# A change to a kernel

A Trainium2 kernel in Tile for eight cores. Each change is traced through the code before it is run; then its result is given, and at the end why.

## The inputs

From the reference program:

~~~python
kernel_name = 'mk_macaron_d1_jaxref_r8_17dc33'
~~~

The reference program's inputs, by name, type and shape, before any split over the cores:

~~~text
L0_attn_x: bfloat16 [8, 512, 128]
L0_attn_W_attn: bfloat16 [384, 128]
L0_attn_W_proj: bfloat16 [128, 128]
L0_attn_lora_attn_A: bfloat16 [128, 64]
L0_attn_lora_attn_B: bfloat16 [64, 384]
L0_attn_lora_proj_A: bfloat16 [128, 64]
L0_attn_lora_proj_B: bfloat16 [64, 128]
L0_attn_bn_gamma: bfloat16 [384]
L0_attn_bn_beta: bfloat16 [384]
L0_ffn_gate_w: bfloat16 [32, 128]
L0_ffn_gate_up_w: bfloat16 [32, 128, 128]
L0_ffn_down_w: bfloat16 [32, 128, 64]
~~~

## The kernel

This version passes the check below.

~~~python
import concourse.bass as bass
import concourse.tile as tile
from concourse import mybir
from concourse.masks import make_identity
F32 = mybir.dt.float32
BF16 = mybir.dt.bfloat16
ALU = mybir.AluOpType
ACT = mybir.ActivationFunctionType
AX = mybir.AxisListType
PSUM = bass.MemoryType.PSUM
EPS = 1e-5
NEG = -1.0e30
def input_shard_spec():
    return {"L0_attn_x": (("core_a", "core_b", "hbm"), None, None)}
def kernel(tc, ins, outs):
    nc = tc.nc
    P = 128
    NT = 4
    x_in = ins["L0_attn_x"]
    out = outs[0]
    groups = [list(range(8))]
    from contextlib import ExitStack
    with ExitStack() as st:
        cst = st.enter_context(tc.sbuf_pool(name="cst", bufs=1))
        wk = st.enter_context(tc.sbuf_pool(name="wk", bufs=1))
        rot = st.enter_context(tc.sbuf_pool(name="rot", bufs=4))
        pg = st.enter_context(tc.tile_pool(name="pg", bufs=2, space=PSUM))
        pu = st.enter_context(tc.tile_pool(name="pu", bufs=2, space=PSUM))
        py = st.enter_context(tc.tile_pool(name="py", bufs=1, space=PSUM))
        pm = st.enter_context(tc.tile_pool(name="pm", bufs=3, space=PSUM))
        x_sb = cst.tile([P, NT, 128], BF16, name="x_sb")
        nc.sync.dma_start(out=x_sb[:], in_=x_in[0].rearrange("(i p) c -> p i c", p=P))
        gate_sb = cst.tile([32, 128], BF16, name="gate_sb")
        nc.scalar.dma_start(out=gate_sb[:], in_=ins["L0_ffn_gate_w"][:, :])
        wgu = cst.tile([P, 2, 16, 128], BF16, name="wgu")
        gu_d = ins["L0_ffn_gate_up_w"]
        for jh in range(2):
            for g in range(2):
                src = gu_d[:, g * 64:(g + 1) * 64, :].rearrange(
                    "e (k j) h -> e k j h", k=4)[:, :, jh * 8:(jh + 1) * 8, :]
                eng = nc.sync if g == 0 else nc.scalar
                eng.dma_start(out=wgu[:, g, jh * 8:(jh + 1) * 8, :], in_=src)
        dwn = cst.tile([P, 32, 64], BF16, name="dwn")
        nc.sync.dma_start(out=dwn[:], in_=ins["L0_ffn_down_w"].rearrange("e h d -> h e d"))
        wat = cst.tile([P, 3, 128], BF16, name="wat")
        nc.scalar.dma_start(out=wat[:], in_=ins["L0_attn_W_attn"].rearrange("(i j) c -> i j c", j=3))
        la = cst.tile([P, 64], BF16, name="la")
        nc.sync.dma_start(out=la[:], in_=ins["L0_attn_lora_attn_A"][:, :])
        lb = cst.tile([64, 384], BF16, name="lb")
        nc.scalar.dma_start(out=lb[:], in_=ins["L0_attn_lora_attn_B"][:, :])
        wpr = cst.tile([P, 128], BF16, name="wpr")
        nc.sync.dma_start(out=wpr[:], in_=ins["L0_attn_W_proj"][:, :])
        pa = cst.tile([P, 64], BF16, name="pa")
        nc.scalar.dma_start(out=pa[:], in_=ins["L0_attn_lora_proj_A"][:, :])
        pb = cst.tile([64, 128], BF16, name="pb")
        nc.sync.dma_start(out=pb[:], in_=ins["L0_attn_lora_proj_B"][:, :])
        gam = cst.tile([P, 3], BF16, name="gam")
        bet = cst.tile([P, 3], BF16, name="bet")
        with nc.allow_non_contiguous_dma("gamma/beta"):
            nc.scalar.dma_start(out=gam[:], in_=ins["L0_attn_bn_gamma"].rearrange("(g p) -> p g", p=P))
            nc.sync.dma_start(out=bet[:], in_=ins["L0_attn_bn_beta"].rearrange("(g p) -> p g", p=P))
        ident = cst.tile([P, 128], BF16, name="ident")
        make_identity(nc, ident[:])
        identf = cst.tile([P, 128], F32, name="identf")
        nc.gpsimd.tensor_copy(identf[:], ident[:])
        mask = cst.tile([P, 128], BF16, name="mask")
        nc.gpsimd.memset(mask[:], 0.0)
        nc.gpsimd.affine_select(out=mask[:], in_=mask[:], pattern=[[-1, 128]],
                                compare_op=ALU.is_ge, fill=NEG, base=0, channel_multiplier=1)
        mhalf = cst.tile([P, NT], F32, name="mhalf")
        nc.gpsimd.memset(mhalf[:], -0.5)
        gateT = cst.tile([P, 32], BF16, name="gateT")
        ps = pm.tile([P, 32], BF16, tag="m")
        nc.tensor.transpose(ps[:], gate_sb[:], ident[:32, :32])
        nc.vector.tensor_copy(gateT[:], ps[:])
        wT = cst.tile([P, 2, 16, 128], BF16, name="wT")
        dT = cst.tile([P, 16, 128], BF16, name="dT")
        k = 0
        for jh in range(2):
            for g in range(2):
                ps = pm.tile([P, 8, 128], BF16, tag="m")
                for j in range(8):
                    nc.tensor.transpose(ps[:, j, :], wgu[:, g, jh * 8 + j, :], ident[:])
                if g == 0:
                    nc.scalar.copy(wT[:, g, jh * 8:(jh + 1) * 8, :], ps[:])
                else:
                    nc.vector.tensor_copy(wT[:, g, jh * 8:(jh + 1) * 8, :], ps[:])
        dwv = dwn[:].rearrange("h e (k j) -> h j (e k)", k=4)
        for jh in range(2):
            ps = pm.tile([P, 8, 128], BF16, tag="m")
            for j in range(8):
                nc.tensor.transpose(ps[:, j, :], dwv[:, jh * 8 + j, :], ident[:])
            nc.any.tensor_copy(dT[:, jh * 8:(jh + 1) * 8, :], ps[:])
        laT = cst.tile([64, 128], BF16, name="laT")
        ps = pm.tile([64, 128], BF16, tag="m")
        nc.tensor.transpose(ps[:], la[:], ident[:])
        nc.vector.tensor_copy(laT[:], ps[:])
        ps = pm.tile([P, 384], F32, tag="m")
        nc.tensor.matmul(ps[:], laT[:], lb[:], start=True, stop=True)
        wm = cst.tile([P, 3, 128], BF16, name="wm")
        nc.vector.tensor_tensor(wm[:].rearrange("p j c -> p (j c)"), ps[:],
                                wat[:].rearrange("p j c -> p (j c)"), op=ALU.add)
        wmT = cst.tile([P, 128, 3], BF16, name="wmT")
        ps = pm.tile([P, 3, 128], BF16, tag="m")
        for j in range(3):
            nc.tensor.transpose(ps[:, j, :], wm[:, j, :], ident[:])
        nc.vector.tensor_copy(wmT[:].rearrange("p i j -> p j i"), ps[:])
        wmTf = wmT[:].rearrange("p i j -> p (i j)")
        paT = cst.tile([64, 128], BF16, name="paT")
        ps = pm.tile([64, 128], BF16, tag="m")
        nc.tensor.transpose(ps[:], pa[:], ident[:])
        nc.vector.tensor_copy(paT[:], ps[:])
        ps = pm.tile([P, 128], F32, tag="m")
        nc.tensor.matmul(ps[:], wpr[:], ident[:], start=True, stop=False)
        nc.tensor.matmul(ps[:], pb[:], paT[:], start=False, stop=True)
        wmpT = cst.tile([P, 128], BF16, name="wmpT")
        nc.vector.tensor_copy(wmpT[:], ps[:])
        ps = pm.tile([P, 128], F32, tag="m")
        nc.tensor.matmul(ps[:], wpr[:], wmpT[:], start=True, stop=True)
        wcT = cst.tile([P, 128], BF16, name="wcT")
        nc.vector.tensor_copy(wcT[:], ps[:])
        def layernorm_T(src, nm):
            st6 = wk.tile([P, NT, 6], F32, name="st6" + nm)
            mv = wk.tile([P, NT, 2], F32, name="mv" + nm)
            ve = wk.tile([P, NT], F32, name="ve" + nm)
            rs = wk.tile([P, NT], F32, name="rs" + nm)
            z = wk.tile([P, NT, 128], BF16, name="z" + nm)
            zT = wk.tile([P, NT, 128], BF16, name="zT" + nm)
            for i in range(NT):
                nc.vector.bn_stats(out=st6[:, i, :], in_=src[:, i, :])
            for i in range(NT):
                nc.vector.bn_aggr(out=mv[:, i, :], in_=st6[:, i, :])
            nc.vector.tensor_scalar_add(ve[:], mv[:, :, 1], EPS)
            nc.gpsimd.tensor_tensor(rs[:], ve[:], mhalf[:], op=ALU.pow)
            pz = pm.tile([P, NT, 128], BF16, tag="m")
            for i in range(NT):
                nc.vector.tensor_scalar(z[:, i, :], src[:, i, :], mv[:, i, 0:1], rs[:, i:i + 1],
                                        op0=ALU.subtract, op1=ALU.mult)
                nc.tensor.transpose(pz[:, i, :], z[:, i, :], ident[:])
            nc.vector.tensor_copy(zT[:], pz[:])
            return zT
        def ffn(src, nm):
            zT = layernorm_T(src, nm)
            zTf = zT[:].rearrange("p i t -> p (i t)")
            pl = pm.tile([P, NT, 32], F32, tag="m")
            for i in range(NT):
                nc.tensor.matmul(pl[:, i, :], zT[:, i, :], gateT[:], start=True, stop=True)
            lg = wk.tile([P, NT, 32], F32, name="lg" + nm)
            nc.vector.tensor_copy(lg[:], pl[:])
            m8 = wk.tile([P, NT, 8], F32, name="m8" + nm)
            rep = wk.tile([P, NT, 32], F32, name="rep" + nm)
            for i in range(NT):
                nc.vector.max(out=m8[:, i, :], in_=lg[:, i, :])
                nc.vector.match_replace(out=rep[:, i, :], in_to_replace=m8[:, i, :],
                                        in_values=lg[:, i, :], imm_value=NEG)
            ex = wk.tile([P, NT, 32], F32, name="ex" + nm)
            nc.vector.tensor_tensor(lg[:], lg[:], m8[:, :, 0:1].to_broadcast([P, NT, 32]), op=ALU.subtract)
            nc.scalar.activation(ex[:], lg[:], ACT.Exp)
            nc.vector.scalar_tensor_tensor(ex[:], rep[:], 0.1 * NEG, ex[:], op0=ALU.is_lt, op1=ALU.mult)
            sm = wk.tile([P, NT], F32, name="sm" + nm)
            nc.vector.tensor_reduce(out=sm[:], in_=ex[:], axis=AX.X, op=ALU.add)
            nc.vector.tensor_scalar_mul(sm[:], sm[:], 2.0)
            rc = wk.tile([P, NT], F32, name="rc" + nm)
            nc.vector.reciprocal(rc[:], sm[:])
            cb = wk.tile([P, NT, 32], BF16, name="cb" + nm)
            nc.vector.tensor_tensor(cb[:], ex[:], rc[:].unsqueeze(2).to_broadcast([P, NT, 32]), op=ALU.mult)
            cbx = wk.tile([P, NT, 32, 4], BF16, name="cbx" + nm)
            nc.vector.tensor_copy(cbx[:], cb[:].unsqueeze(3).to_broadcast([P, NT, 32, 4]))
            pw = pm.tile([P, NT, 128], BF16, tag="m")
            for i in range(NT):
                nc.tensor.transpose(pw[:, i, :], cbx[:, i, :, :].rearrange("p e k -> p (e k)"), ident[:])
            wbc = wk.tile([P, 512], BF16, name="wbc" + nm)
            nc.vector.tensor_copy(wbc[:], pw[:].rearrange("p i t -> p (i t)"))
            y = py.tile([P, NT, 128], F32, tag="y")
            for j in range(16):
                g = pg.tile([P, 512], F32, tag="g")
                u = pu.tile([P, 512], F32, tag="u")
                nc.tensor.matmul(g[:], wT[:, 0, j, :], zTf, start=True, stop=True)
                nc.tensor.matmul(u[:], wT[:, 1, j, :], zTf, start=True, stop=True)
                s = rot.tile([P, 512], BF16, tag="s")
                nc.scalar.activation(s[:], g[:], ACT.Silu)
                t = rot.tile([P, 512], BF16, tag="t")
                nc.vector.tensor_tensor(t[:], s[:], u[:], op=ALU.mult)
                h = rot.tile([P, 512], BF16, tag="h")
                nc.vector.tensor_tensor(h[:], t[:], wbc[:], op=ALU.mult)
                for i in range(NT):
                    nc.tensor.matmul(y[:, i, :], h[:, i * 128:(i + 1) * 128], dT[:, j, :],
                                     start=(j == 0 and i == 0), stop=(j == 15), skip_group_check=True)
            return y
        y1 = ffn(x_sb, "a")
        x1 = wk.tile([P, NT, 128], F32, name="x1")
        nc.vector.tensor_tensor(x1[:], x_sb[:], y1[:], op=ALU.add)
        zT = layernorm_T(x1, "b")
        zTf = zT[:].rearrange("p i t -> p (i t)")
        stats = wk.tile([P, 6], F32, name="stats")
        xkv = wk.tile([P, 2, 512], BF16, name="xkv")
        pq = []
        for c in range(3):
            ps = pm.tile([P, 512], F32, tag="m")
            nc.tensor.matmul(ps[:], wmTf[:, c * 128:(c + 1) * 128], zTf, start=True, stop=True)
            pq.append(ps)
            st6 = wk.tile([P, 6], F32, name=f"bst{c}")
            mv = wk.tile([P, 2], F32, name=f"bmv{c}")
            nc.vector.bn_stats(out=st6[:], in_=ps[:])
            nc.vector.bn_aggr(out=mv[:], in_=st6[:])
            nc.vector.tensor_copy(stats[:, c:c + 1], mv[:, 0:1])
            nc.vector.scalar_tensor_tensor(stats[:, 3 + c:4 + c], mv[:, 0:1], mv[:, 0:1], mv[:, 1:2],
                                           op0=ALU.mult, op1=ALU.add)
            if c > 0:
                nc.scalar.copy(xkv[:, c - 1, :], ps[:])
        xq = wk.tile([P, 512], F32, name="xq")
        nc.scalar.copy(xq[:], pq[0][:])
        pst = pm.tile([6, 128], F32, tag="m")
        nc.tensor.transpose(pst[:], stats[:], identf[:])
        mine = wk.tile([6, 128], F32, name="mine")
        nc.vector.tensor_copy(mine[:], pst[:])
        every = wk.tile([6, 8, 128], F32, name="every")
        with tc.collective(replica_groups=groups, shared_outs=[every[:]], sems=1) as cc:
            (recv,) = cc.sems
            inc = cc.remote_dma_broadcast_einops(every[:], mine[:], remote_sem=recv, repeat="R p f -> S p R f")
            cc.wait_inc(recv, inc, acquire=[every[:]])
        pst = pm.tile([P, 6], F32, tag="m")
        for r in range(8):
            nc.tensor.matmul(pst[:], every[:, r, :], identf[:6, :6], start=(r == 0), stop=(r == 7))
        gs = wk.tile([P, 6], F32, name="gs")
        nc.vector.tensor_scalar_mul(gs[:], pst[:], 0.125)
        msq = wk.tile([P, 3], F32, name="msq")
        nc.vector.tensor_tensor(msq[:], gs[:, 0:3], gs[:, 0:3], op=ALU.mult)
        var = wk.tile([P, 3], F32, name="var")
        nc.vector.tensor_tensor(var[:], gs[:, 3:6], msq[:], op=ALU.subtract)
        nc.vector.tensor_scalar(var[:], var[:], 0.0, EPS, op0=ALU.max, op1=ALU.add)
        rstd = wk.tile([P, 3], F32, name="rstd")
        nc.gpsimd.tensor_tensor(rstd[:], var[:], mhalf[:, 0:3], op=ALU.pow)
        av = wk.tile([P, 3], F32, name="av")
        nc.vector.tensor_tensor(av[:], rstd[:], gam[:], op=ALU.mult)
        bv = wk.tile([P, 3], F32, name="bv")
        nc.vector.tensor_tensor(bv[:], gs[:, 0:3], av[:], op=ALU.mult)
        nc.vector.tensor_tensor(bv[:], bet[:], bv[:], op=ALU.subtract)
        ak = wk.tile([P, 1], F32, name="ak")
        nc.vector.tensor_scalar_mul(ak[:], av[:, 1:2], float(128 ** -0.5))
        qs = wk.tile([P, 2], F32, name="qs")
        nc.vector.tensor_scalar(qs[:, 0:1], av[:, 0:1], ak[:], None, op0=ALU.mult)
        nc.vector.tensor_scalar(qs[:, 1:2], bv[:, 0:1], ak[:], None, op0=ALU.mult)
        qe = wk.tile([P, 512], BF16, name="qe")
        nc.vector.tensor_scalar(qe[:], xq[:], qs[:, 0:1], qs[:, 1:2], op0=ALU.mult, op1=ALU.add)
        wca = wk.tile([P, 128], BF16, name="wca")
        nc.vector.tensor_scalar(wca[:], wcT[:], av[:, 2:3], None, op0=ALU.mult)
        vp = wk.tile([P, NT, 130], BF16, name="vp")
        nc.gpsimd.memset(vp[:, :, 128:129], 1.0)
        ps = pm.tile([P, NT, 128], F32, tag="m")
        for i in range(NT):
            nc.tensor.matmul(ps[:, i, :], xkv[:, 1, i * 128:(i + 1) * 128], wca[:], start=True, stop=True)
        nc.vector.tensor_copy(vp[:, :, 0:128], ps[:])
        bvb = wk.tile([P, 128], BF16, name="bvb")
        nc.vector.tensor_copy(bvb[:], bv[:, 2:3].to_broadcast([P, 128]))
        ps = pm.tile([P, 128], F32, tag="m")
        nc.tensor.matmul(ps[:], bvb[:], wcT[:], start=True, stop=True)
        x1b = wk.tile([P, NT, 128], F32, name="x1b")
        nc.vector.tensor_tensor(x1b[:], x1[:], ps[:].unsqueeze(1).to_broadcast([P, NT, 128]), op=ALU.add)
        x2 = wk.tile([P, NT, 128], F32, name="x2")
        for i in range(NT):
            n = (i + 1) * 128
            ss = pg.tile([P, 512], F32, tag="g")
            nc.tensor.matmul(ss[:, :n], qe[:, i * 128:(i + 1) * 128], xkv[:, 0, :n], start=True, stop=False)
            nc.tensor.matmul(ss[:, n - 128:n], ident[:], mask[:], start=False, stop=True)
            nm = rot.tile([P, 1], F32, tag="nm")
            nc.vector.tensor_reduce(out=nm[:], in_=ss[:, :n], axis=AX.X, op=ALU.max)
            nc.vector.tensor_scalar_mul(nm[:], nm[:], -1.0)
            p = rot.tile([P, 512], BF16, tag="p")
            nc.scalar.activation(p[:, :n], ss[:, :n], ACT.Exp, bias=nm[:])
            pp = pu.tile([P, 512], BF16, tag="u")
            for b in range(i + 1):
                nc.tensor.transpose(pp[:, b * 128:(b + 1) * 128], p[:, b * 128:(b + 1) * 128], ident[:])
            pT = rot.tile([P, 512], BF16, tag="pT")
            nc.vector.tensor_copy(pT[:, :n], pp[:, :n])
            po = pm.tile([P, 130], F32, tag="m")
            for b in range(i + 1):
                nc.tensor.matmul(po[:, :129], pT[:, b * 128:(b + 1) * 128], vp[:, b, :129],
                                 start=(b == 0), stop=(b == i))
            ri = rot.tile([P, 1], F32, tag="ri")
            nc.vector.reciprocal(ri[:], po[:, 128:129])
            nc.vector.scalar_tensor_tensor(x2[:, i, :], po[:, 0:128], ri[:], x1b[:, i, :],
                                           op0=ALU.mult, op1=ALU.add)
        y2 = ffn(x2, "c")
        res = wk.tile([P, 512], BF16, name="res")
        nc.vector.tensor_tensor(res[:], x2[:].rearrange("p i c -> p (i c)"),
                                y2[:].rearrange("p i c -> p (i c)"), op=ALU.add)
        allr = wk.tile([P, 8, 512], BF16, name="allr")
        with tc.collective(replica_groups=groups, shared_outs=[allr[:]], sems=1) as cc:
            (recv,) = cc.sems
            inc = cc.remote_dma_broadcast_einops(allr[:], res[:], remote_sem=recv, repeat="R p f -> S p R f")
            cc.wait_inc(recv, inc, acquire=[allr[:]])
        nc.sync.dma_start(out=out.rearrange("r (i p) c -> p r i c", p=P),
                          in_=allr[:].rearrange("p r (i c) -> p r i c", i=NT))
~~~

## The check

Each version is built for the chip and then run in the instruction-level simulator with its race detector on. The run must end, and the outputs must be finite and agree with the reference within bounds. A version can fail by a data race, a semaphore race, a deadlock, NaN or inf, wrong values, a read of memory that it has not written, or a refusal by the build. The simulator fills memory that was never written with NaN and refuses most reads of bytes that still belong to an earlier tile. Tile gives a tile its slot at its first write; tiles of one tag take their slots in the order in which the code first writes them, while other ready work may be reordered; a deadlock over slots is found when the kernel is built. The race detector takes semaphore waits and drains, with what follows from them, as order. Queue order serves between TensorE's matmuls and transposes, except in the row-tile case below; on another engine it does not order a compute instruction's write after an earlier compute instruction's read, whatever the distance. It also counts as data races, when nothing orders them, two engines on one PSUM bank and 32-partition quadrant, reads included; two matmuls from different row tiles of one tiling mode into one bank and quadrant; and two Pool instructions in which different Q7 cores both read or both write the same 16 partitions, the cores being counted from each operand's start partition. A wait on an engine's compute instruction covers its earlier compute instructions. Most reads of SBUF or PSUM bytes last written under another tensor's name are refused, padding included.

## Change 1, to the kernel above

~~~diff
--- before.py
+++ after.py
@@ -10,12 +10,11 @@
 PSUM = bass.MemoryType.PSUM
 EPS = 1e-5
 NEG = -1.0e30
+P = 128
 def input_shard_spec():
     return {"L0_attn_x": (("core_a", "core_b", "hbm"), None, None)}
 def kernel(tc, ins, outs):
     nc = tc.nc
-    P = 128
-    NT = 4
     x_in = ins["L0_attn_x"]
     out = outs[0]
     groups = [list(range(8))]
@@ -23,13 +22,14 @@
     with ExitStack() as st:
         cst = st.enter_context(tc.sbuf_pool(name="cst", bufs=1))
         wk = st.enter_context(tc.sbuf_pool(name="wk", bufs=1))
-        rot = st.enter_context(tc.sbuf_pool(name="rot", bufs=4))
+        rot = st.enter_context(tc.sbuf_pool(name="rot", bufs=8))
         pg = st.enter_context(tc.tile_pool(name="pg", bufs=2, space=PSUM))
         pu = st.enter_context(tc.tile_pool(name="pu", bufs=2, space=PSUM))
-        py = st.enter_context(tc.tile_pool(name="py", bufs=1, space=PSUM))
-        pm = st.enter_context(tc.tile_pool(name="pm", bufs=3, space=PSUM))
-        x_sb = cst.tile([P, NT, 128], BF16, name="x_sb")
-        nc.sync.dma_start(out=x_sb[:], in_=x_in[0].rearrange("(i p) c -> p i c", p=P))
+        py = st.enter_context(tc.tile_pool(name="py", bufs=2, space=PSUM))
+        pm = st.enter_context(tc.tile_pool(name="pm", bufs=2, space=PSUM))
+        x_sb = cst.tile([P, 2, 2, 128], BF16, name="x_sb")
+        nc.sync.dma_start(out=x_sb[:].rearrange("p h i c -> p h (i c)"),
+                          in_=x_in[0].rearrange("(h p i) c -> p h (i c)", h=2, i=2))
         gate_sb = cst.tile([32, 128], BF16, name="gate_sb")
         nc.scalar.dma_start(out=gate_sb[:], in_=ins["L0_ffn_gate_w"][:, :])
         wgu = cst.tile([P, 2, 16, 128], BF16, name="wgu")
@@ -43,252 +43,362 @@
         dwn = cst.tile([P, 32, 64], BF16, name="dwn")
         nc.sync.dma_start(out=dwn[:], in_=ins["L0_ffn_down_w"].rearrange("e h d -> h e d"))
         wat = cst.tile([P, 3, 128], BF16, name="wat")
-        nc.scalar.dma_start(out=wat[:], in_=ins["L0_attn_W_attn"].rearrange("(i j) c -> i j c", j=3))
+        nc.sync.dma_start(out=wat[:], in_=ins["L0_attn_W_attn"].rearrange("(i j) c -> i j c", j=3))
         la = cst.tile([P, 64], BF16, name="la")
         nc.sync.dma_start(out=la[:], in_=ins["L0_attn_lora_attn_A"][:, :])
         lb = cst.tile([64, 384], BF16, name="lb")
-        nc.scalar.dma_start(out=lb[:], in_=ins["L0_attn_lora_attn_B"][:, :])
+        nc.sync.dma_start(out=lb[:], in_=ins["L0_attn_lora_attn_B"][:, :])
         wpr = cst.tile([P, 128], BF16, name="wpr")
         nc.sync.dma_start(out=wpr[:], in_=ins["L0_attn_W_proj"][:, :])
         pa = cst.tile([P, 64], BF16, name="pa")
-        nc.scalar.dma_start(out=pa[:], in_=ins["L0_attn_lora_proj_A"][:, :])
+        nc.sync.dma_start(out=pa[:], in_=ins["L0_attn_lora_proj_A"][:, :])
         pb = cst.tile([64, 128], BF16, name="pb")
         nc.sync.dma_start(out=pb[:], in_=ins["L0_attn_lora_proj_B"][:, :])
         gam = cst.tile([P, 3], BF16, name="gam")
         bet = cst.tile([P, 3], BF16, name="bet")
         with nc.allow_non_contiguous_dma("gamma/beta"):
-            nc.scalar.dma_start(out=gam[:], in_=ins["L0_attn_bn_gamma"].rearrange("(g p) -> p g", p=P))
+            nc.sync.dma_start(out=gam[:], in_=ins["L0_attn_bn_gamma"].rearrange("(g p) -> p g", p=P))
             nc.sync.dma_start(out=bet[:], in_=ins["L0_attn_bn_beta"].rearrange("(g p) -> p g", p=P))
         ident = cst.tile([P, 128], BF16, name="ident")
         make_identity(nc, ident[:])
+        epsb = cst.tile([P, 1], F32, name="epsb")
+        nc.gpsimd.memset(epsb[:], EPS)
+        mhalf = cst.tile([P, 4], F32, name="mhalf")
+        nc.gpsimd.memset(mhalf[:], -0.5)
         identf = cst.tile([P, 128], F32, name="identf")
         nc.gpsimd.tensor_copy(identf[:], ident[:])
-        mask = cst.tile([P, 128], BF16, name="mask")
-        nc.gpsimd.memset(mask[:], 0.0)
-        nc.gpsimd.affine_select(out=mask[:], in_=mask[:], pattern=[[-1, 128]],
-                                compare_op=ALU.is_ge, fill=NEG, base=0, channel_multiplier=1)
-        mhalf = cst.tile([P, NT], F32, name="mhalf")
-        nc.gpsimd.memset(mhalf[:], -0.5)
+        msk = cst.tile([P, 2, 2, 128], BF16, name="msk")
+        nc.gpsimd.memset(msk[:], 0.0)
+        for i in range(2):
+            for k in range(2):
+                nc.gpsimd.affine_select(out=msk[:, i, k, :], in_=msk[:, i, k, :], pattern=[[-1, 128]],
+                                        compare_op=ALU.is_ge, fill=NEG, base=(0 if k <= i else -1),
+                                        channel_multiplier=1)
+        wT = cst.tile([P, 2, 16, 128], BF16, name="wT")
+        dT = cst.tile([P, 16, 128], BF16, name="dT")
+        dwv = dwn[:].rearrange("h e (k j) -> h j (e k)", k=4)
+        def prep_w(q):
+            for g in range(2):
+                pool, tag = (pg, "g") if g == 0 else (pu, "u")
+                if q >= 2:
+                    pool, tag = pm, "m"
+                ps = pool.tile([P, 4, 128], BF16, tag=tag)
+                for j in range(4):
+                    nc.tensor.transpose(ps[:, j, :], wgu[:, g, q * 4 + j, :], ident[:])
+                if g == 0:
+                    nc.scalar.copy(wT[:, g, q * 4:(q + 1) * 4, :], ps[:])
+                else:
+                    nc.vector.tensor_copy(wT[:, g, q * 4:(q + 1) * 4, :], ps[:])
+        def prep_d(q):
+            ps = pm.tile([P, 8, 128], BF16, tag="m")
+            for j in range(8):
+                nc.tensor.transpose(ps[:, j, :], dwv[:, q * 8 + j, :], ident[:])
+            nc.scalar.copy(dT[:, q * 8:(q + 1) * 8, :], ps[:])
+        def ln_stats(src, n, nm):
+            st6 = wk.tile([P, n, 6], F32, name="st6" + nm)
+            mv = wk.tile([P, n, 2], F32, name="mv" + nm)
+            for i in range(n):
+                nc.vector.bn_stats(out=st6[:, i, :], in_=src[i])
+            for i in range(n):
+                nc.vector.bn_aggr(out=mv[:, i, :], in_=st6[:, i, :])
+            return mv
+        def ln_rstd(mv, n, nm, on_act):
+            rs = wk.tile([P, n], F32, name="rs" + nm)
+            nmr = wk.tile([P, n], F32, name="nmr" + nm)
+            if on_act:
+                lv = wk.tile([P, n], F32, name="lv" + nm)
+                nc.scalar.activation(lv[:], mv[:, :, 1], ACT.Ln, bias=epsb[:])
+                nc.scalar.activation(rs[:], lv[:], ACT.Exp, scale=-0.5)
+            else:
+                ve = wk.tile([P, n], F32, name="ve" + nm)
+                nc.vector.tensor_scalar_add(ve[:], mv[:, :, 1], EPS)
+                nc.gpsimd.tensor_tensor(rs[:], ve[:], mhalf[:, :n], op=ALU.pow)
+            nc.vector.scalar_tensor_tensor(nmr[:], mv[:, :, 0], -1.0, rs[:], op0=ALU.mult, op1=ALU.mult)
+            return rs, nmr
+        def ln_apply(src, mv, rs, nmr, o, zT, nm):
+            z = wk.tile([P, 2, 128], BF16, name="z" + nm)
+            pz = pm.tile([P, 2, 128], BF16, tag="m")
+            for i in range(2):
+                k = o + i
+                if i == 0:
+                    nc.vector.tensor_scalar(z[:, i, :], src[k], mv[:, k, 0:1], rs[:, k:k + 1],
+                                            op0=ALU.subtract, op1=ALU.mult)
+                else:
+                    nc.scalar.activation(z[:, i, :], src[k], ACT.Identity, bias=nmr[:, k:k + 1],
+                                         scale=rs[:, k:k + 1])
+                nc.tensor.transpose(pz[:, i, :], z[:, i, :], ident[:])
+            nc.vector.tensor_copy(zT, pz[:].rearrange("p i t -> p (i t)"))
         gateT = cst.tile([P, 32], BF16, name="gateT")
+        def router(zT, nm):
+            pl = pm.tile([P, 2, 32], F32, tag="m")
+            for i in range(2):
+                nc.tensor.matmul(pl[:, i, :], zT[:, i * 128:(i + 1) * 128], gateT[:], start=True, stop=True)
+            m8 = wk.tile([P, 2, 8], F32, name="m8" + nm)
+            rep = wk.tile([P, 2, 32], F32, name="rep" + nm)
+            lg = wk.tile([P, 2, 32], F32, name="lg" + nm)
+            nc.vector.tensor_copy(lg[:], pl[:])
+            for i in range(2):
+                nc.vector.max(out=m8[:, i, :], in_=lg[:, i, :])
+            for i in range(2):
+                nc.vector.match_replace(out=rep[:, i, :], in_to_replace=m8[:, i, :],
+                                        in_values=lg[:, i, :], imm_value=NEG)
+            nc.vector.tensor_tensor(lg[:], lg[:], m8[:, :, 0:1].to_broadcast([P, 2, 32]), op=ALU.subtract)
+            th = wk.tile([P, 2, 32], F32, name="th" + nm)
+            nc.scalar.activation(th[:], lg[:], ACT.Tanh, scale=0.5)
+            dn = wk.tile([P, 2, 32], F32, name="dn" + nm)
+            nc.vector.tensor_scalar(dn[:], th[:], -1.0, 1.0, op0=ALU.mult, op1=ALU.add)
+            nc.vector.reciprocal(dn[:], dn[:])
+            ex = wk.tile([P, 2, 32], F32, name="ex" + nm)
+            nc.vector.scalar_tensor_tensor(ex[:], th[:], 1.0, dn[:], op0=ALU.add, op1=ALU.mult)
+            nc.vector.scalar_tensor_tensor(ex[:], rep[:], 0.1 * NEG, ex[:], op0=ALU.is_lt, op1=ALU.mult)
+            sm = wk.tile([P, 2], F32, name="sm" + nm)
+            nc.vector.tensor_reduce(out=sm[:], in_=ex[:], axis=AX.X, op=ALU.add)
+            nc.vector.tensor_scalar_mul(sm[:], sm[:], 2.0)
+            nc.vector.reciprocal(sm[:], sm[:])
+            cb = wk.tile([P, 2, 32], BF16, name="cb" + nm)
+            nc.vector.tensor_tensor(cb[:], ex[:], sm[:].unsqueeze(2).to_broadcast([P, 2, 32]), op=ALU.mult)
+            cbx = wk.tile([P, 2, 32, 4], BF16, name="cbx" + nm)
+            nc.gpsimd.tensor_copy(cbx[:], cb[:].unsqueeze(3).to_broadcast([P, 2, 32, 4]))
+            pw = pm.tile([P, 2, 128], BF16, tag="m")
+            for i in range(2):
+                nc.tensor.transpose(pw[:, i, :], cbx[:, i, :, :].rearrange("p e k -> p (e k)"), ident[:])
+            wbc = wk.tile([P, 256], BF16, name="wbc" + nm)
+            nc.vector.tensor_copy(wbc[:], pw[:].rearrange("p i t -> p (i t)"))
+            return wbc
+        def ffn_front(jj, zT, act_u):
+            g = pg.tile([P, 2, 256], F32, tag="g")
+            u = pu.tile([P, 2, 256], F32, tag="u")
+            for b in range(2):
+                nc.tensor.matmul(g[:, b, :], wT[:, 0, 2 * jj + b, :], zT, start=True, stop=True)
+            for b in range(2):
+                nc.tensor.matmul(u[:, b, :], wT[:, 1, 2 * jj + b, :], zT, start=True, stop=True)
+            s = rot.tile([P, 2, 256], BF16, tag="s")
+            nc.scalar.activation(s[:], g[:], ACT.Silu)
+            t = rot.tile([P, 2, 256], BF16, tag="t")
+            if act_u:
+                ub = rot.tile([P, 2, 256], BF16, tag="ub")
+                nc.scalar.copy(ub[:], u[:])
+                nc.vector.tensor_tensor(t[:], s[:], ub[:], op=ALU.mult)
+            else:
+                nc.vector.tensor_tensor(t[:], s[:], u[:], op=ALU.mult)
+            return t
+        def ffn_back(jj, t, wbc, y, started, pool_h):
+            h = rot.tile([P, 2, 256], BF16, tag="h")
+            eng = nc.gpsimd if pool_h else nc.vector
+            eng.tensor_tensor(h[:], t[:], wbc[:].unsqueeze(1).to_broadcast([P, 2, 256]), op=ALU.mult)
+            for b in range(2):
+                for i in range(2):
+                    nc.tensor.matmul(y[:, i, :], h[:, b, i * 128:(i + 1) * 128], dT[:, 2 * jj + b, :],
+                                     start=(not started and jj == 0 and b == 0 and i == 0),
+                                     stop=(jj == 7 and b == 1), skip_group_check=True)
+        POOL_H = (0, 2, 4, 6)
+        ACT_U = (2, 5)
+        x_t = [x_sb[:, 0, 0, :], x_sb[:, 0, 1, :], x_sb[:, 1, 0, :], x_sb[:, 1, 1, :]]
+        mv = ln_stats(x_t, 4, "a")
+        rs, nmr = ln_rstd(mv, 4, "a", True)
         ps = pm.tile([P, 32], BF16, tag="m")
         nc.tensor.transpose(ps[:], gate_sb[:], ident[:32, :32])
         nc.vector.tensor_copy(gateT[:], ps[:])
-        wT = cst.tile([P, 2, 16, 128], BF16, name="wT")
-        dT = cst.tile([P, 16, 128], BF16, name="dT")
-        k = 0
-        for jh in range(2):
-            for g in range(2):
-                ps = pm.tile([P, 8, 128], BF16, tag="m")
-                for j in range(8):
-                    nc.tensor.transpose(ps[:, j, :], wgu[:, g, jh * 8 + j, :], ident[:])
-                if g == 0:
-                    nc.scalar.copy(wT[:, g, jh * 8:(jh + 1) * 8, :], ps[:])
+        prep_w(0)
+        zTa = [wk.tile([P, 256], BF16, name=f"zTa{h}") for h in range(2)]
+        ln_apply(x_t, mv, rs, nmr, 0, zTa[0][:], "a0")
+        ln_apply(x_t, mv, rs, nmr, 2, zTa[1][:], "a1")
+        prep_w(1)
+        ys = [py.tile([P, 2, 128], F32, tag="y", name=f"y1_{h}") for h in range(2)]
+        for h in range(2):
+            nc.tensor.matmul(ys[h][:].rearrange("p i c -> p (i c)"), ident[:],
+                             x_sb[:, h].rearrange("p i c -> p (i c)"),
+                             start=True, stop=False, skip_group_check=True)
+        wb = [None, None]
+        LAG = 2
+        def ffn_loop(zT, wsel, y, started, hooks):
+            ts = []
+            for jj in range(8 + LAG):
+                if jj < 8:
+                    ts.append(ffn_front(jj, zT, jj in ACT_U))
+                if jj in hooks:
+                    hooks[jj]()
+                if jj >= LAG:
+                    ffn_back(jj - LAG, ts[jj - LAG], wb[wsel], y, started, (jj - LAG) in POOL_H)
+        def set_wb(i, zT, nm):
+            wb[i] = router(zT, nm)
+        ffn_loop(zTa[0][:], 0, ys[0], True, {
+            0: lambda: set_wb(0, zTa[0], "a0"),
+            1: lambda: (prep_w(2), prep_d(0)),
+            3: lambda: prep_w(3),
+            4: lambda: prep_d(1),
+            6: lambda: set_wb(1, zTa[1], "a1")})
+        wm = cst.tile([P, 3, 128], BF16, name="wm")
+        wmT = cst.tile([P, 128, 3], BF16, name="wmT")
+        wcT = cst.tile([P, 128], BF16, name="wcT")
+        wmTf = wmT[:].rearrange("p i j -> p (i j)")
+        def prep_attn():
+            laT = cst.tile([64, 128], BF16, name="laT")
+            ps = pm.tile([64, 128], BF16, tag="m")
+            nc.tensor.transpose(ps[:], la[:], ident[:])
+            nc.scalar.copy(laT[:], ps[:])
+            ps = pm.tile([P, 384], F32, tag="m")
+            nc.tensor.matmul(ps[:], ident[:], wat[:].rearrange("p j c -> p (j c)"), start=True, stop=False)
+            nc.tensor.matmul(ps[:], laT[:], lb[:], start=False, stop=True)
+            nc.scalar.copy(wm[:].rearrange("p j c -> p (j c)"), ps[:])
+            ps = pm.tile([P, 3, 128], BF16, tag="m")
+            for j in range(3):
+                nc.tensor.transpose(ps[:, j, :], wm[:, j, :], ident[:])
+            nc.scalar.copy(wmT[:].rearrange("p i j -> p j i"), ps[:])
+        def prep_proj():
+            paT = cst.tile([64, 128], BF16, name="paT")
+            ps = pm.tile([64, 128], BF16, tag="m")
+            nc.tensor.transpose(ps[:], pa[:], ident[:])
+            nc.vector.tensor_copy(paT[:], ps[:])
+            ps = pm.tile([P, 128], F32, tag="m")
+            nc.tensor.matmul(ps[:], wpr[:], ident[:], start=True, stop=False)
+            nc.tensor.matmul(ps[:], pb[:], paT[:], start=False, stop=True)
+            wmpT = cst.tile([P, 128], BF16, name="wmpT")
+            nc.vector.tensor_copy(wmpT[:], ps[:])
+            ps = pm.tile([P, 128], F32, tag="m")
+            nc.tensor.matmul(ps[:], wpr[:], wmpT[:], start=True, stop=True)
+            nc.vector.tensor_copy(wcT[:], ps[:])
+        xq = wk.tile([P, 512], F32, name="xq")
+        xkv = wk.tile([P, 2, 512], BF16, name="xkv")
+        bst = wk.tile([P, 3, 2, 6], F32, name="bst")
+        zTb = wk.tile([P, 2, 256], BF16, name="zTb")
+        def qkv(h):
+            src = [ys[h][:, 0, :], ys[h][:, 1, :]]
+            mv = ln_stats(src, 2, f"b{h}")
+            rs, nmr = ln_rstd(mv, 2, f"b{h}", False)
+            ln_apply(src, mv, rs, nmr, 0, zTb[:, h, :], f"b{h}")
+            for c in range(3):
+                if h == 0:
+                    ps = pm.tile([P, 256], F32, tag="m")
                 else:
-                    nc.vector.tensor_copy(wT[:, g, jh * 8:(jh + 1) * 8, :], ps[:])
-        dwv = dwn[:].rearrange("h e (k j) -> h j (e k)", k=4)
-        for jh in range(2):
-            ps = pm.tile([P, 8, 128], BF16, tag="m")
-            for j in range(8):
-                nc.tensor.transpose(ps[:, j, :], dwv[:, jh * 8 + j, :], ident[:])
-            nc.any.tensor_copy(dT[:, jh * 8:(jh + 1) * 8, :], ps[:])
-        laT = cst.tile([64, 128], BF16, name="laT")
-        ps = pm.tile([64, 128], BF16, tag="m")
-        nc.tensor.transpose(ps[:], la[:], ident[:])
-        nc.vector.tensor_copy(laT[:], ps[:])
-        ps = pm.tile([P, 384], F32, tag="m")
-        nc.tensor.matmul(ps[:], laT[:], lb[:], start=True, stop=True)
-        wm = cst.tile([P, 3, 128], BF16, name="wm")
-        nc.vector.tensor_tensor(wm[:].rearrange("p j c -> p (j c)"), ps[:],
-                                wat[:].rearrange("p j c -> p (j c)"), op=ALU.add)
-        wmT = cst.tile([P, 128, 3], BF16, name="wmT")
-        ps = pm.tile([P, 3, 128], BF16, tag="m")
-        for j in range(3):
-            nc.tensor.transpose(ps[:, j, :], wm[:, j, :], ident[:])
-        nc.vector.tensor_copy(wmT[:].rearrange("p i j -> p j i"), ps[:])
-        wmTf = wmT[:].rearrange("p i j -> p (i j)")
-        paT = cst.tile([64, 128], BF16, name="paT")
-        ps = pm.tile([64, 128], BF16, tag="m")
-        nc.tensor.transpose(ps[:], pa[:], ident[:])
-        nc.vector.tensor_copy(paT[:], ps[:])
-        ps = pm.tile([P, 128], F32, tag="m")
-        nc.tensor.matmul(ps[:], wpr[:], ident[:], start=True, stop=False)
-        nc.tensor.matmul(ps[:], pb[:], paT[:], start=False, stop=True)
-        wmpT = cst.tile([P, 128], BF16, name="wmpT")
-        nc.vector.tensor_copy(wmpT[:], ps[:])
-        ps = pm.tile([P, 128], F32, tag="m")
-        nc.tensor.matmul(ps[:], wpr[:], wmpT[:], start=True, stop=True)
-        wcT = cst.tile([P, 128], BF16, name="wcT")
-        nc.vector.tensor_copy(wcT[:], ps[:])
-        def layernorm_T(src, nm):
-            st6 = wk.tile([P, NT, 6], F32, name="st6" + nm)
-            mv = wk.tile([P, NT, 2], F32, name="mv" + nm)
-            ve = wk.tile([P, NT], F32, name="ve" + nm)
-            rs = wk.tile([P, NT], F32, name="rs" + nm)
-            z = wk.tile([P, NT, 128], BF16, name="z" + nm)
-            zT = wk.tile([P, NT, 128], BF16, name="zT" + nm)
-            for i in range(NT):
-                nc.vector.bn_stats(out=st6[:, i, :], in_=src[:, i, :])
-            for i in range(NT):
-                nc.vector.bn_aggr(out=mv[:, i, :], in_=st6[:, i, :])
-            nc.vector.tensor_scalar_add(ve[:], mv[:, :, 1], EPS)
-            nc.gpsimd.tensor_tensor(rs[:], ve[:], mhalf[:], op=ALU.pow)
-            pz = pm.tile([P, NT, 128], BF16, tag="m")
-            for i in range(NT):
-                nc.vector.tensor_scalar(z[:, i, :], src[:, i, :], mv[:, i, 0:1], rs[:, i:i + 1],
-                                        op0=ALU.subtract, op1=ALU.mult)
-                nc.tensor.transpose(pz[:, i, :], z[:, i, :], ident[:])
-            nc.vector.tensor_copy(zT[:], pz[:])
-            return zT
-        def ffn(src, nm):
-            zT = layernorm_T(src, nm)
-            zTf = zT[:].rearrange("p i t -> p (i t)")
-            pl = pm.tile([P, NT, 32], F32, tag="m")
-            for i in range(NT):
-                nc.tensor.matmul(pl[:, i, :], zT[:, i, :], gateT[:], start=True, stop=True)
-            lg = wk.tile([P, NT, 32], F32, name="lg" + nm)
-            nc.vector.tensor_copy(lg[:], pl[:])
-            m8 = wk.tile([P, NT, 8], F32, name="m8" + nm)
-            rep = wk.tile([P, NT, 32], F32, name="rep" + nm)
-            for i in range(NT):
-                nc.vector.max(out=m8[:, i, :], in_=lg[:, i, :])
-                nc.vector.match_replace(out=rep[:, i, :], in_to_replace=m8[:, i, :],
-                                        in_values=lg[:, i, :], imm_value=NEG)
-            ex = wk.tile([P, NT, 32], F32, name="ex" + nm)
-            nc.vector.tensor_tensor(lg[:], lg[:], m8[:, :, 0:1].to_broadcast([P, NT, 32]), op=ALU.subtract)
-            nc.scalar.activation(ex[:], lg[:], ACT.Exp)
-            nc.vector.scalar_tensor_tensor(ex[:], rep[:], 0.1 * NEG, ex[:], op0=ALU.is_lt, op1=ALU.mult)
-            sm = wk.tile([P, NT], F32, name="sm" + nm)
-            nc.vector.tensor_reduce(out=sm[:], in_=ex[:], axis=AX.X, op=ALU.add)
-            nc.vector.tensor_scalar_mul(sm[:], sm[:], 2.0)
-            rc = wk.tile([P, NT], F32, name="rc" + nm)
-            nc.vector.reciprocal(rc[:], sm[:])
-            cb = wk.tile([P, NT, 32], BF16, name="cb" + nm)
-            nc.vector.tensor_tensor(cb[:], ex[:], rc[:].unsqueeze(2).to_broadcast([P, NT, 32]), op=ALU.mult)
-            cbx = wk.tile([P, NT, 32, 4], BF16, name="cbx" + nm)
-            nc.vector.tensor_copy(cbx[:], cb[:].unsqueeze(3).to_broadcast([P, NT, 32, 4]))
-            pw = pm.tile([P, NT, 128], BF16, tag="m")
-            for i in range(NT):
-                nc.tensor.transpose(pw[:, i, :], cbx[:, i, :, :].rearrange("p e k -> p (e k)"), ident[:])
-            wbc = wk.tile([P, 512], BF16, name="wbc" + nm)
-            nc.vector.tensor_copy(wbc[:], pw[:].rearrange("p i t -> p (i t)"))
-            y = py.tile([P, NT, 128], F32, tag="y")
-            for j in range(16):
-                g = pg.tile([P, 512], F32, tag="g")
-                u = pu.tile([P, 512], F32, tag="u")
-                nc.tensor.matmul(g[:], wT[:, 0, j, :], zTf, start=True, stop=True)
-                nc.tensor.matmul(u[:], wT[:, 1, j, :], zTf, start=True, stop=True)
-                s = rot.tile([P, 512], BF16, tag="s")
-                nc.scalar.activation(s[:], g[:], ACT.Silu)
-                t = rot.tile([P, 512], BF16, tag="t")
-                nc.vector.tensor_tensor(t[:], s[:], u[:], op=ALU.mult)
-                h = rot.tile([P, 512], BF16, tag="h")
-                nc.vector.tensor_tensor(h[:], t[:], wbc[:], op=ALU.mult)
-                for i in range(NT):
-                    nc.tensor.matmul(y[:, i, :], h[:, i * 128:(i + 1) * 128], dT[:, j, :],
-                                     start=(j == 0 and i == 0), stop=(j == 15), skip_group_check=True)
-            return y
-        y1 = ffn(x_sb, "a")
-        x1 = wk.tile([P, NT, 128], F32, name="x1")
-        nc.vector.tensor_tensor(x1[:], x_sb[:], y1[:], op=ALU.add)
-        zT = layernorm_T(x1, "b")
-        zTf = zT[:].rearrange("p i t -> p (i t)")
-        stats = wk.tile([P, 6], F32, name="stats")
-        xkv = wk.tile([P, 2, 512], BF16, name="xkv")
-        pq = []
+                    pool, tag = ((pg, "g"), (pg, "g"), (pu, "u"))[c]
+                    ps = pool.tile([P, 256], F32, tag=tag)
+                nc.tensor.matmul(ps[:], wmTf[:, c * 128:(c + 1) * 128], zTb[:, h, :], start=True, stop=True)
+                nc.vector.bn_stats(out=bst[:, c, h, :], in_=ps[:])
+                if c == 0:
+                    nc.scalar.copy(xq[:, h * 256:(h + 1) * 256], ps[:])
+                else:
+                    nc.scalar.copy(xkv[:, c - 1, h * 256:(h + 1) * 256], ps[:])
+        ffn_loop(zTa[1][:], 1, ys[1], True, {0: prep_attn, 2: lambda: qkv(0), 4: prep_proj})
+        qkv(1)
+        stats = wk.tile([P, 9], F32, name="stats")
         for c in range(3):
-            ps = pm.tile([P, 512], F32, tag="m")
-            nc.tensor.matmul(ps[:], wmTf[:, c * 128:(c + 1) * 128], zTf, start=True, stop=True)
-            pq.append(ps)
-            st6 = wk.tile([P, 6], F32, name=f"bst{c}")
-            mv = wk.tile([P, 2], F32, name=f"bmv{c}")
-            nc.vector.bn_stats(out=st6[:], in_=ps[:])
-            nc.vector.bn_aggr(out=mv[:], in_=st6[:])
-            nc.vector.tensor_copy(stats[:, c:c + 1], mv[:, 0:1])
-            nc.vector.scalar_tensor_tensor(stats[:, 3 + c:4 + c], mv[:, 0:1], mv[:, 0:1], mv[:, 1:2],
-                                           op0=ALU.mult, op1=ALU.add)
-            if c > 0:
-                nc.scalar.copy(xkv[:, c - 1, :], ps[:])
-        xq = wk.tile([P, 512], F32, name="xq")
-        nc.scalar.copy(xq[:], pq[0][:])
-        pst = pm.tile([6, 128], F32, tag="m")
+            nc.vector.bn_aggr(out=stats[:, 2 * c:2 * c + 2], in_=bst[:, c].rearrange("p h s -> p (h s)"))
+        nc.vector.tensor_tensor(stats[:, 6:9], stats[:, 0:6:2], stats[:, 0:6:2], op=ALU.mult)
+        sel9 = cst.tile([72, 9], F32, name="sel9")
+        nc.vector.tensor_reduce(out=sel9[:], in_=identf[:72, :72].rearrange("p (r s) -> p s r", s=9),
+                                axis=AX.X, op=ALU.add)
+        sel = cst.tile([72, 6], F32, name="sel")
+        nc.vector.tensor_scalar_mul(sel[:, 0:3], sel9[:, 0:6:2], 0.125)
+        nc.vector.tensor_tensor(sel[:, 3:6], sel9[:, 1:6:2], sel9[:, 6:9], op=ALU.add)
+        nc.vector.tensor_scalar_mul(sel[:, 3:6], sel[:, 3:6], 0.125)
+        pst = pm.tile([9, 128], F32, tag="m")
         nc.tensor.transpose(pst[:], stats[:], identf[:])
-        mine = wk.tile([6, 128], F32, name="mine")
+        mine = wk.tile([9, 128], F32, name="mine")
         nc.vector.tensor_copy(mine[:], pst[:])
-        every = wk.tile([6, 8, 128], F32, name="every")
+        every = wk.tile([72, 128], F32, name="every")
         with tc.collective(replica_groups=groups, shared_outs=[every[:]], sems=1) as cc:
             (recv,) = cc.sems
-            inc = cc.remote_dma_broadcast_einops(every[:], mine[:], remote_sem=recv, repeat="R p f -> S p R f")
+            inc = cc.remote_dma_broadcast_einops(every[:], mine[:], remote_sem=recv, repeat="R p f -> S (R p) f")
             cc.wait_inc(recv, inc, acquire=[every[:]])
         pst = pm.tile([P, 6], F32, tag="m")
-        for r in range(8):
-            nc.tensor.matmul(pst[:], every[:, r, :], identf[:6, :6], start=(r == 0), stop=(r == 7))
+        nc.tensor.matmul(pst[:], every[:], sel[:], start=True, stop=True)
         gs = wk.tile([P, 6], F32, name="gs")
-        nc.vector.tensor_scalar_mul(gs[:], pst[:], 0.125)
+        nc.vector.tensor_copy(gs[:], pst[:])
         msq = wk.tile([P, 3], F32, name="msq")
         nc.vector.tensor_tensor(msq[:], gs[:, 0:3], gs[:, 0:3], op=ALU.mult)
         var = wk.tile([P, 3], F32, name="var")
         nc.vector.tensor_tensor(var[:], gs[:, 3:6], msq[:], op=ALU.subtract)
-        nc.vector.tensor_scalar(var[:], var[:], 0.0, EPS, op0=ALU.max, op1=ALU.add)
+        nc.vector.tensor_scalar_max(var[:], var[:], 0.0)
         rstd = wk.tile([P, 3], F32, name="rstd")
-        nc.gpsimd.tensor_tensor(rstd[:], var[:], mhalf[:, 0:3], op=ALU.pow)
+        nc.scalar.activation(var[:], var[:], ACT.Ln, bias=epsb[:])
+        nc.scalar.activation(rstd[:], var[:], ACT.Exp, scale=-0.5)
+        gsc = cst.tile([P, 3], F32, name="gsc")
+        nc.gpsimd.tensor_copy(gsc[:], gam[:])
+        nc.gpsimd.tensor_scalar_mul(gsc[:, 1:2], gsc[:, 1:2], float(128 ** -0.5))
+        betf = cst.tile([P, 3], F32, name="betf")
+        nc.gpsimd.tensor_copy(betf[:], bet[:])
         av = wk.tile([P, 3], F32, name="av")
-        nc.vector.tensor_tensor(av[:], rstd[:], gam[:], op=ALU.mult)
-        bv = wk.tile([P, 3], F32, name="bv")
-        nc.vector.tensor_tensor(bv[:], gs[:, 0:3], av[:], op=ALU.mult)
-        nc.vector.tensor_tensor(bv[:], bet[:], bv[:], op=ALU.subtract)
-        ak = wk.tile([P, 1], F32, name="ak")
-        nc.vector.tensor_scalar_mul(ak[:], av[:, 1:2], float(128 ** -0.5))
-        qs = wk.tile([P, 2], F32, name="qs")
-        nc.vector.tensor_scalar(qs[:, 0:1], av[:, 0:1], ak[:], None, op0=ALU.mult)
-        nc.vector.tensor_scalar(qs[:, 1:2], bv[:, 0:1], ak[:], None, op0=ALU.mult)
+        nc.vector.tensor_tensor(av[:], rstd[:], gsc[:], op=ALU.mult)
+        qa = wk.tile([P, 1], F32, name="qa")
+        nc.vector.tensor_tensor(qa[:], av[:, 0:1], av[:, 1:2], op=ALU.mult)
+        qb = wk.tile([P, 1], F32, name="qb")
+        nc.vector.tensor_tensor(qb[:], betf[:, 0:1], av[:, 1:2], op=ALU.mult)
+        qn = wk.tile([P, 1], F32, name="qn")
+        nc.vector.scalar_tensor_tensor(qn[:], gs[:, 0:1], qa[:], qb[:], op0=ALU.mult, op1=ALU.subtract)
         qe = wk.tile([P, 512], BF16, name="qe")
-        nc.vector.tensor_scalar(qe[:], xq[:], qs[:, 0:1], qs[:, 1:2], op0=ALU.mult, op1=ALU.add)
+        for h in range(2):
+            nc.vector.tensor_scalar(qe[:, h * 256:(h + 1) * 256], xq[:, h * 256:(h + 1) * 256],
+                                    qa[:], qn[:], op0=ALU.mult, op1=ALU.subtract)
         wca = wk.tile([P, 128], BF16, name="wca")
         nc.vector.tensor_scalar(wca[:], wcT[:], av[:, 2:3], None, op0=ALU.mult)
-        vp = wk.tile([P, NT, 130], BF16, name="vp")
+        vp = wk.tile([P, 4, 130], BF16, name="vp")
         nc.gpsimd.memset(vp[:, :, 128:129], 1.0)
-        ps = pm.tile([P, NT, 128], F32, tag="m")
-        for i in range(NT):
-            nc.tensor.matmul(ps[:, i, :], xkv[:, 1, i * 128:(i + 1) * 128], wca[:], start=True, stop=True)
-        nc.vector.tensor_copy(vp[:, :, 0:128], ps[:])
+        pv = pm.tile([P, 4, 128], F32, tag="m")
+        for i in range(4):
+            nc.tensor.matmul(pv[:, i, :], xkv[:, 1, i * 128:(i + 1) * 128], wca[:], start=True, stop=True)
+        for h in range(2):
+            nc.scalar.copy(vp[:, 2 * h:2 * h + 2, 0:128], pv[:, 2 * h:2 * h + 2, :])
+        x1b = wk.tile([P, 4, 128], F32, name="x1b")
+        bv = wk.tile([P, 1], F32, name="bv")
+        nc.vector.scalar_tensor_tensor(bv[:], gs[:, 2:3], av[:, 2:3], betf[:, 2:3], op0=ALU.mult, op1=ALU.subtract)
         bvb = wk.tile([P, 128], BF16, name="bvb")
-        nc.vector.tensor_copy(bvb[:], bv[:, 2:3].to_broadcast([P, 128]))
-        ps = pm.tile([P, 128], F32, tag="m")
-        nc.tensor.matmul(ps[:], bvb[:], wcT[:], start=True, stop=True)
-        x1b = wk.tile([P, NT, 128], F32, name="x1b")
-        nc.vector.tensor_tensor(x1b[:], x1[:], ps[:].unsqueeze(1).to_broadcast([P, NT, 128]), op=ALU.add)
-        x2 = wk.tile([P, NT, 128], F32, name="x2")
-        for i in range(NT):
-            n = (i + 1) * 128
+        nc.vector.tensor_scalar(bvb[:], bv[:].to_broadcast([P, 128]), -1.0, None, op0=ALU.mult)
+        for h in range(2):
+            nc.tensor.matmul(ys[h][:], bvb[:], wcT[:].unsqueeze(1).to_broadcast([P, 2, 128]),
+                             start=False, stop=True, skip_group_check=True)
+            nc.scalar.copy(x1b[:, 2 * h:2 * h + 2, :], ys[h][:])
+        x2 = wk.tile([P, 4, 128], F32, name="x2")
+        def attn_tile(k):
+            h, i = k // 2, k % 2
+            n = 256 * (h + 1)
             ss = pg.tile([P, 512], F32, tag="g")
-            nc.tensor.matmul(ss[:, :n], qe[:, i * 128:(i + 1) * 128], xkv[:, 0, :n], start=True, stop=False)
-            nc.tensor.matmul(ss[:, n - 128:n], ident[:], mask[:], start=False, stop=True)
+            nc.tensor.matmul(ss[:, :n], qe[:, k * 128:(k + 1) * 128], xkv[:, 0, :n], start=True, stop=False)
+            nc.tensor.matmul(ss[:, n - 256:n], ident[:], msk[:, i].rearrange("p k t -> p (k t)"),
+                             start=False, stop=True)
             nm = rot.tile([P, 1], F32, tag="nm")
-            nc.vector.tensor_reduce(out=nm[:], in_=ss[:, :n], axis=AX.X, op=ALU.max)
-            nc.vector.tensor_scalar_mul(nm[:], nm[:], -1.0)
+            nc.vector.tensor_reduce(out=nm[:], in_=ss[:, :n], axis=AX.X, op=ALU.max, negate=True)
             p = rot.tile([P, 512], BF16, tag="p")
             nc.scalar.activation(p[:, :n], ss[:, :n], ACT.Exp, bias=nm[:])
             pp = pu.tile([P, 512], BF16, tag="u")
-            for b in range(i + 1):
+            for b in range(n // 128):
                 nc.tensor.transpose(pp[:, b * 128:(b + 1) * 128], p[:, b * 128:(b + 1) * 128], ident[:])
             pT = rot.tile([P, 512], BF16, tag="pT")
             nc.vector.tensor_copy(pT[:, :n], pp[:, :n])
             po = pm.tile([P, 130], F32, tag="m")
-            for b in range(i + 1):
+            for b in range(n // 128):
                 nc.tensor.matmul(po[:, :129], pT[:, b * 128:(b + 1) * 128], vp[:, b, :129],
-                                 start=(b == 0), stop=(b == i))
+                                 start=(b == 0), stop=(b == n // 128 - 1))
             ri = rot.tile([P, 1], F32, tag="ri")
             nc.vector.reciprocal(ri[:], po[:, 128:129])
-            nc.vector.scalar_tensor_tensor(x2[:, i, :], po[:, 0:128], ri[:], x1b[:, i, :],
+            nc.vector.scalar_tensor_tensor(x2[:, k, :], po[:, 0:128], ri[:], x1b[:, k, :],
                                            op0=ALU.mult, op1=ALU.add)
-        y2 = ffn(x2, "c")
-        res = wk.tile([P, 512], BF16, name="res")
-        nc.vector.tensor_tensor(res[:], x2[:].rearrange("p i c -> p (i c)"),
-                                y2[:].rearrange("p i c -> p (i c)"), op=ALU.add)
-        allr = wk.tile([P, 8, 512], BF16, name="allr")
-        with tc.collective(replica_groups=groups, shared_outs=[allr[:]], sems=1) as cc:
-            (recv,) = cc.sems
-            inc = cc.remote_dma_broadcast_einops(allr[:], res[:], remote_sem=recv, repeat="R p f -> S p R f")
-            cc.wait_inc(recv, inc, acquire=[allr[:]])
-        nc.sync.dma_start(out=out.rearrange("r (i p) c -> p r i c", p=P),
-                          in_=allr[:].rearrange("p r (i c) -> p r i c", i=NT))
+        zTc = wk.tile([P, 2, 256], BF16, name="zTc")
+        def ln3(h):
+            src = [x2[:, 2 * h + i, :] for i in range(2)]
+            mv = ln_stats(src, 2, f"c{h}")
+            rs, nmr = ln_rstd(mv, 2, f"c{h}", False)
+            ln_apply(src, mv, rs, nmr, 0, zTc[:, h, :], f"c{h}")
+        for k in range(4):
+            attn_tile(k)
+            if k == 1:
+                ln3(0)
+        ln3(1)
+        res = wk.tile([P, 2, 256], BF16, name="res")
+        allr = [wk.tile([P, 8, 256], BF16, name=f"allr{h}") for h in range(2)]
+        for h in range(2):
+            y = py.tile([P, 2, 128], F32, tag="y")
+            if h == 0:
+                hooks = {0: lambda: set_wb(0, zTc[:, 0, :], "c0"), 6: lambda: set_wb(1, zTc[:, 1, :], "c1")}
+            else:
+                hooks = {}
+            ffn_loop(zTc[:, h, :], h, y, False, hooks)
+            nc.vector.tensor_tensor(res[:, h, :], x2[:, 2 * h:2 * h + 2, :].rearrange("p i c -> p (i c)"),
+                                    y[:].rearrange("p i c -> p (i c)"), op=ALU.add)
+            with tc.collective(replica_groups=groups, shared_outs=[allr[h][:]], sems=1) as cc:
+                (recv,) = cc.sems
+                inc = cc.remote_dma_broadcast_einops(allr[h][:], res[:, h, :], remote_sem=recv,
+                                                     repeat="R p f -> S p R f")
+                cc.wait_inc(recv, inc, acquire=[allr[h][:]])
+            nc.sync.dma_start(
+                out=out.rearrange("r (h p i) c -> h p r (i c)", h=2, i=2)[h], in_=allr[h][:])
~~~

### Trace

1. The hunks, in order.
 - `P` becomes global and `NT` goes. `rot` goes to 8 buffers, `py` to 2 and `pm` from 3 to 2.
 - `x_sb` becomes [128,2,2,128] with token order `(h p i)`. Several loads move to `nc.sync`.
 - `epsb`, `mhalf` [P,4] and `msk` [P,2,2,128] are built on Pool.
 - `prep_w` and `prep_d` fill `wT` and `dT` through tags g, u, m. LayerNorm is split into `ln_stats`, `ln_rstd`, `ln_apply`. `router` uses Tanh.
 - `ffn_front`, `ffn_back` and `ffn_loop` run with a lag of 2 and hooks. `ys[h]` starts from an identity matmul of `x_sb`.
 - `qkv(h)`, `stats` [P,9], `sel9`, `sel` and `every` [72,128] replace the eight-matmul sum.
 - The BatchNorm folding is rewritten, `ys[h]` gets one more matmul, and attention runs over 256-token halves.
 - The last FFN runs per half, each with its own `allr[h]` collective and output DMA.

2. PSUM space. `pg` 2, `pu` 2, `py` 2 and `pm` 2 make 8 banks, the number the Trainium skill gives. The widest tiles, such as `g` at 2*256*4 = 2048 bytes, `pv` at 2048 and `ss` at 2048, take one bank each. SBUF growth is about 30 KiB in `rot` and is small against 208 KiB.

3. Token order. `"(h p i) c -> p h (i c)"` puts token 256h+2p+i at partition p, tile k = 2h+i. `zT` columns are i*128+p, so `xq`, `xkv`, `x1b` and `x2` share that order. The output view `"r (h p i) c -> h p r (i c)"` inverts it.
 Does the mask follow? A key in tile k, column t, is allowed when 2t+k <= 2p+i. For k <= i this is p-t >= 0, base 0; for i=0, k=1 it is p-t-1 >= 0, base -1. The code writes `base=(0 if k <= i else -1)`. Row p=0, i=0 still has k=0, t=0 open, so no row is wholly masked. For h=1, n=512 and the mask lies on columns 256..511 only, with the first half fully visible. The order is consistent.

4. Are weights written before their first read?
 - `prep_w(0)` and `prep_w(1)` give `wT` columns 0..7, for jj 0..3.
 - Hook 1 runs `prep_w(2)`, columns 8..11, read by jj 4 and 5. Hook 3 runs `prep_w(3)`, columns 12..15, read by jj 6 and 7.
 - `prep_d(0)` at hook 1 gives `dT` 0..7, first read by `ffn_back(0)` at jj=2. `prep_d(1)` at hook 4 gives 8..15, first read by `ffn_back(4)` at jj=6.
 - `wb[0]` is set at hook 0 and read at jj=2. `wb[1]` is set at hook 6 of the first loop, before the second loop.
 - `wmT` comes from hook 0 of the second loop and `qkv(0)` runs at hook 2. `wcT` comes from hook 4.
 Every producer stands earlier in code order.

5. Accumulation in `ys[h]`. The identity matmul has `start=True` over all 256 columns, so the bits are set there. `ffn_back` with `started=True` never sets start, so jj 0 to 7 add. `qkv` reads, then `matmul(ys[h][:], bvb[:], ...)` with `start=False` adds again. The Trainium skill says VectorE and ScalarE accesses leave the bits alone, and no other tile takes that bank meanwhile, as `py` has two slots. In the last loops `start` is true only for jj=0, b=0, i=0; the second column block then finds its bits clear and overwrites. In `g`, b=1 with `start=True` clears bits of b=0, but b=0 is complete. The sums hold.

6. Could slots deadlock? Tag y is first written as ys0, ys1, then two `y`; ys0 is last read by the `x1b` copy, which needs nothing from the later `y`. The tag m tiles `pz`, `pl`, `pw`, `ps` are short-lived, each copied out before a third is needed. `pw` waits on Pool's `cbx`, whose inputs are finished Vector work. The `t` tiles live across two trips with 8 slots. `ss`, `pp` and `po` use three different tags. No cycle appears.

7. Bank conflicts. `bn_stats` on Vector and `copy` on Scalar read the same `ps`; `ln_apply` reads `ys[h]` from both engines. These are accesses to one tile, so the framework tracks and serializes them by bank. Two live tiles never share a bank. Closed.

8. Operand legality. Pool touches only SBUF, as in `cbx` from `cb`, `h` from `t` and `wbc`, `gsc`, `betf`, `rs`. No Vector instruction has two PSUM tensors: `t` uses `s` and `u`, `res` uses `x2` and `y`. All operands start at partition 0. `vp` column 129 is never read, since `:129` stops at 128.

9. Router value. With d = lg - max <= 0, (1+tanh(d/2))/(1-tanh(d/2)) = exp(d). `dn` lies in [1,2], so the reciprocal is safe. Selection with `rep` below -1e29 and the factor 2.0 are as before. The loss near th = -1 is about 1e-7 absolute, which is negligible.

10. BatchNorm statistics. `bn_aggr` merges two 6-word groups into mean and variance at columns 2c, 2c+1; columns 6..8 hold squared means. `sel9[(r s), s']` is 1 where s = s', from identity columns 9r+s'. `sel` columns 0..2 average the means; 3..5 average `1:6:2` plus `6:9`. Hence gs[:,3:6] - gs² is the pooled variance. With `"R p f -> S (R p) f"` rank r lands on partitions 9r..9r+8, matching 72 = 8*9. How the helper treats a partition composed of two axes is not printed; the shapes agree, and DMA has no quadrant restriction that the Trainium skill states.

11. Affine folding. `qn` = mean*qa - beta*ak, and `qe` = xq*qa - qn, equal to the former query. `bv` is the negated bias and `bvb` multiplies by -1. The key bias stays dropped, being constant per softmax row. `nm` uses `negate=True` in place of the separate multiply. Ln gets `var` clipped at 0 plus EPS, so no NaN arises.

12. The two final collectives use separate `allr[h]` tensors, and `res[:, 1, :]` is written while only `res[:, 0, :]` may be in flight. Each output DMA follows its own `wait_inc` with `acquire`. No byte is shared.

13. Weighing. No fault was reached. The riskiest new access is the `(R p)` write into `every`; `acquire=[every[:]]` orders it and the 8*9 partitions cover what the `sel` matmul reads. The later accumulation into `ys[h]` is closed by the bits set in step 5. A pass is expected, with the remaining doubt on unseen builder checks.

Verdict before the run: it passes the check (chance of passing: 83 in 100).

### Result

The version passed the check.

## Why change 1 passed

A near version read memory that it had not written, or went out of bounds:

~~~text
concourse.bass_interp.WorkerFailure: Worker process crashed during simulation: 1 (exit code 1), 2 (exit code 1), 3 (exit code 1), 4 (exit code 1), 5 (exit code 1), 6 (exit code 1), 7 (exit code 1), 8 (exit code 1)
Worker 1 raised RuntimeError: Attempt to read data for sbuf tensor dT_168 (id: 24) accessed memory that's uninitialized
(The other workers' errors are in this exception's `raised`, and on stderr.)
~~~

From that version to this one (the hunks that bear on the fault; 2 others are left out):

~~~diff
--- before.py
+++ after.py
@@ -166,5 +166,5 @@
             nc.vector.tensor_copy(wbc[:], pw[:].rearrange("p i t -> p (i t)"))
             return wbc
-        def ffn_step(jj, zT, wbc, y, started, act_u, pool_h):
+        def ffn_front(jj, zT, act_u):
             g = pg.tile([P, 2, 256], F32, tag="g")
             u = pu.tile([P, 2, 256], F32, tag="u")
@@ -182,4 +182,6 @@
             else:
                 nc.vector.tensor_tensor(t[:], s[:], u[:], op=ALU.mult)
+            return t
+        def ffn_back(jj, t, wbc, y, started, pool_h):
             h = rot.tile([P, 2, 256], BF16, tag="h")
             eng = nc.gpsimd if pool_h else nc.vector
@@ -208,14 +210,23 @@
                              x_sb[:, h].rearrange("p i c -> p (i c)"),
                              start=True, stop=False, skip_group_check=True)
-        wb0 = router(zTa[0], "a0")
-        wb1 = None
-        for jj in range(8):
-            ffn_step(jj, zTa[0][:], wb0, ys[0], True, jj in ACT_U, jj in POOL_H)
-            if jj in (1, 3):
-                prep_w(2 + jj // 2)
-            if jj in (0, 2):
-                prep_d(jj // 2)
-            if jj == 5:
-                wb1 = router(zTa[1], "a1")
+        wb = [None, None]
+        LAG = 2
+        def ffn_loop(zT, wsel, y, started, hooks):
+            ts = []
+            for jj in range(8 + LAG):
+                if jj < 8:
+                    ts.append(ffn_front(jj, zT, jj in ACT_U))
+                if jj in hooks:
+                    hooks[jj]()
+                if jj >= LAG:
+                    ffn_back(jj - LAG, ts[jj - LAG], wb[wsel], y, started, (jj - LAG) in POOL_H)
+        def set_wb(i, zT, nm):
+            wb[i] = router(zT, nm)
+        ffn_loop(zTa[0][:], 0, ys[0], True, {
+            0: lambda: set_wb(0, zTa[0], "a0"),
+            1: lambda: (prep_w(2), prep_d(0)),
+            3: lambda: prep_w(3),
+            4: lambda: prep_d(1),
+            6: lambda: set_wb(1, zTa[1], "a1")})
         wm = cst.tile([P, 3, 128], BF16, name="wm")
         wmT = cst.tile([P, 128, 3], BF16, name="wmT")
~~~

The easiest place to break was the order in which `dT` and `wT` are filled inside the first FFN loop. Tile takes its dependencies from code order, so a matmul that reads `dT[:, 2 * jj + b, :]` before the code writes those columns has no producer to wait for; the simulator then finds unwritten bytes.

In the near version `ffn_step(jj, ...)` ran front and back together, and only afterwards came `if jj in (0, 2): prep_d(jj // 2)`. At jj=0 its matmuls read `dT` columns 0 and 1 before `prep_d(0)` had written 0 to 7. That fits the message, which names `dT_168` as uninitialized.

Here `ffn_back` lags: `if jj >= LAG:` with `LAG = 2` puts the first `dT` read at trip 2, after the hook at trip 1 has run `prep_d(0)`. `ffn_back(4)` reads columns 8 and 9 at trip 6, after `prep_d(1)` at trip 4. `wT` columns 8 to 11 come at trip 1 and are read from trip 4; 12 to 15 come at trip 3 and are read from trip 6. `wb[0]`, set at trip 0, is also passed first at trip 2. The rule comes from the message and the stated check: memory must be written before it is read.

On a chip. No chip run of this version is shown, and a pass in the simulator leaves that open.

The trace in hindsight. The forecast was right. Step 4 decided it: its trip counts for `dT`, `wT` and `wb` recount correctly, and the near version failed at exactly that place. The last step nevertheless called the `(R p)` write into `every` the riskiest access.

Step 7: "the framework tracks and serializes them by bank" is what the Tile description states for two engines within a tensor. Step 12: "Each output DMA follows its own `wait_inc` with `acquire`" is true of the code order; the wait itself executes nothing by default, and the DMA is held because it reads `allr[h]`, named in `acquire`.

Step 10 left the helper's handling of a composed partition axis open; the pass settles that for the simulator. Step 6 sampled the slots without running each one, and the build settles them.

To carry over. When weight preparation is moved into hooks of an unrolled loop, list for each trip which columns the hook writes and which the same trip reads, and check that the write stands earlier in code order.
